# A change to a kernel

A Trainium2 kernel in raw Bass. Each change is traced through the code before it is run; then its result is given, and at the end why.

## The inputs

The reference program's inputs, by name, type and shape:

~~~text
x: float32 [4, 256, 256]
fside_BxS2xS2_0: float32 [4, 256, 256]
ctx_1024: float32 [4, 256, 128]
L0_attn_Wq: float32 [256, 256]
L0_attn_Wk: float32 [256, 256]
L0_attn_Wv: float32 [256, 256]
L0_attn_Wo: float32 [256, 256]
L0_ffn_w_gate: float32 [256, 1024]
L0_ffn_w_up: float32 [256, 1024]
L0_ffn_w_down: float32 [1024, 256]
L1_attn_norm_w: float32 [256]
L1_attn_W_skip: float32 [512, 256]
L1_attn_W_in: float32 [512, 256]
L1_attn_conv_w: float32 [512, 1, 4]
L1_attn_conv_b: float32 [512]
L1_attn_W_d1: float32 [128, 512]
L1_attn_W_d2: float32 [512, 128]
L1_attn_b_d2: float32 [512]
L1_attn_W_Bm: float32 [16, 512]
L1_attn_W_Cm: float32 [16, 512]
L1_attn_A_log: float32 [512, 16]
L1_attn_W_D: float32 [512]
L1_attn_W_out: float32 [256, 512]
L1_xattn_Wq: float32 [128, 128]
L1_xattn_bq: float32 [128]
L1_xattn_Wk: float32 [128, 128]
L1_xattn_bk: float32 [128]
L1_ffn_router_weight: float32 [32, 256]
L1_ffn_w_gate: float32 [32, 256, 96]
L1_ffn_w_up: float32 [32, 256, 96]
L1_ffn_w_down: float32 [32, 96, 256]
L1_ffn_sw_gate: float32 [256, 512]
L1_ffn_sw_up: float32 [256, 512]
L1_ffn_sw_down: float32 [512, 256]
L1_ffn_sgate_w: float32 [256, 1]
~~~

## The kernel

This version passes the check below. Parts that the changes do not touch are left out, as marked.

~~~python
from contextlib import ExitStack, contextmanager
import numpy as np
import concourse.bass as bass
from concourse import mybir
F32 = mybir.dt.float32
BF16 = mybir.dt.bfloat16
F32R = mybir.dt.float32r
ALU = mybir.AluOpType
ACT = mybir.ActivationFunctionType
AX = mybir.AxisListType
P = 128
B, S, D = 4, 256, 256
TT = S // P
# ... lines 14 to 19 left out
EI, NS, R, KC = 512, 16, 128, 4
KE = EI // P
# ... lines 22 to 32 left out
NQ = 4
# ... lines 34 to 39 left out
    def __init__(self, sem, per, lanes=1):
        self.sem, self.steps, self.per = sem, per, per * lanes
    def credit(self, eng, passes=1):
        eng.sem_inc(self.sem, passes * self.per)
    def now(self, eng, i, k, lane=0):
        eng.wait_ge(self.sem, (i + 1) * self.per + lane * self.steps + k + 1)
    def before(self, eng, i, k, lane=0):
# ... lines 47 to 51 left out
def buffers(ctx, nc):
    def sb(name, shape, dt=F32):
        return ctx.enter_context(nc.sbuf_tensor(name, shape, dt))
    def ps(name, banks=1):
        return ctx.enter_context(nc.psum_tensor(name, [P, 512 * banks], F32))
# ... lines 57 to 64 left out
        for sem in self.stale:
# ... lines 66 to 68 left out
        for sem in self.cleared:
            self.nc.release_semaphore(sem)
        self.cleared, self.stale, self.used = [], self.stale + self.used, []
class Norm:
    def __init__(self, ctx, nc):
        sb, _ = buffers(ctx, nc)
        self.nc, self.sems = nc, Semaphores(nc)
        self.X = sb("X", [P, B, TT, D])
# ... lines 77 to 83 left out
        self.half = sb("plus_half", [P, B * TT])
# ... lines 85 to 87 left out
        self.ident = sb("identity", [P, P])
        self.ones = sb("ones", [P, P])
        sem = lambda n: nc.alloc_semaphore(n)
# ... lines 91 to 99 left out
    def statistics(self, eng, r, b):
        with fresh_addresses(self.nc):
            for h in range(TT):
                eng.bn_stats(self.stats[:, b * TT + h, :], self.X[:, b, h, :]).then_inc(self.stats_ready, 1)
    def vector(self, eng, r, beside=None):
# ... lines 105 to 119 left out
    def gpsimd(self, eng, r):
# ... lines 121 to 123 left out
        eng.tensor_scalar(self.ve[:, :], self.mv[:, :, 1], EPS_LN, None, ALU.add).then_inc(self.ve_ready, 1)
# ... lines 125 to 129 left out
    def tensor(self, eng, r, banks, src=None, ready=None, per=1):
# ... lines 131 to 145 left out
    def scalar(self, eng, r, banks, scale=None, after=None):
# ... lines 147 to 158 left out
def split_product(eng, out, terms, start=True, stop=True):
    parts = [(a, b) for sh, sl, mh, ml in terms for a, b in ((sh, mh), (sh, ml), (sl, mh))]
    for s, (a, b) in enumerate(parts):
        mm = eng.matmul(out, a, b, start=(start and s == 0), stop=(stop and s == len(parts) - 1), skip_group_check=True)
    return mm
class SplitX:
    def __init__(self, nm, sb, name):
        self.nm = nm
        self.high, self.low = (sb(f"{name}_x_{n}", [P, KD, T], F32R) for n in ("high", "low"))
        self.high_ready, self.low_ready = (nm.sems.new(f"{name}_x_{n}_ready") for n in ("high", "low"))
    def half(self, k, i):
        return tuple(x[:, k, i * HALF:(i + 1) * HALF] for x in (self.high, self.low))
    def scalar(self, eng, r, b):
        if b % 2:
            at = slice((b - 1) * S, (b + 1) * S)
            eng.wait_ge(self.nm.xnT_ready, r * B + b + 1)
            eng.activation(self.high[:, :, at], self.nm.xnT[:, :, at], ACT.Copy).then_inc(self.high_ready, 1)
# ... lines 176 to 193 left out
    sb, _ = buffers(ctx, nc)
    return {n: (sb(n, shape), nc.alloc_semaphore(f"{n}_loaded")) for n, shape in shapes}
def load_weights(eng, w, dram):
    for name, (tile, sem) in w.items():
        eng.dma_start(tile[(slice(None),) * len(tile.shape)], dram[name]).then_inc(sem, 16)
def attention(nc, nm, w, split, dram):
    with ExitStack() as ctx:
        sb, ps = buffers(ctx, nc)
# ... lines 202 to 210 left out
        rows = sb("a_neg_max_rows", [P, 2, S], F32R)
# ... lines 212 to 219 left out
        sem = lambda n: nm.sems.new(n)
        wq_scaled, masks_in, v_ones, zeroed, ones_r = (sem(f"a_{n}") for n in ("wq_scaled", "masks_in", "v_ones", "zeroed", "ones_r"))
        w_high, w_low = ({e: sem(f"a_{e}_{n}") for e in ("wq", "wk")} for n in ("high", "low"))
        pj_ps, high_r, part_r, v_ps, v_sb, s_ps, mx_r, nt_ps, row_r, t_ps, ex_r = (
            sem(f"a_{n}") for n in ("proj_ps", "high_r", "part_r", "v_ps", "v_sb", "scores_ps", "max_r", "max_ps", "rows_r",
# ... lines 225 to 245 left out
        def _(eng):
            for b in range(B):
                eng.dma_start(nm.X[:, b, :, :], dram["x"][b]).then_inc(nm.x_loaded[b], 16)
# ... lines 249 to 251 left out
        def _(eng):
            nm.sems.clear_stale(eng)
            eng.memset(nm.mhalf[:, :], -0.5).then_inc(nm.consts, 1)
            eng.memset(nm.half[:, :], 0.5).then_inc(nm.consts, 1)
            eng.memset(nm.ones[:, :], 1.0).then_inc(nm.consts, 1)
            eng.memset(nm.ident[:, :], 0.0).then_inc(nm.consts, 1)
# ... lines 258 to 284 left out
        def _(eng):
# ... lines 286 to 300 left out
            def scores(step, pair):
                b, g = step // G, step % G
                eng.wait_ge(part_r, 4 * b + 2 * (g // 2) + 2)
# ... lines 304 to 312 left out
            def turn_max(step):
# ... lines 314 to 316 left out
                else:
                    eng.wait_ge(part_r, 2)
# ... lines 319 to 336 left out
            def values(step):
# ... lines 338 to 341 left out
                else:
                    eng.wait_ge(part_r, 3)
# ... lines 344 to 355 left out
            def turn_out(b):
                eng.wait_ge(nrm_r, G * b + G)
                if b < B - 1:
                    eng.wait_ge(part_r, 4 * (b + 1) + 4 if b == B - 2 else 4 * (b + 2) + 2)
# ... lines 360 to 366 left out
            def project_out(b):
                eng.wait_ge(xo_sb, b + 1)
                if b < B - 2:
                    eng.wait_ge(part_r, 4 * (b + 2) + 3)
# ... lines 371 to 386 left out
            eng.wait_ge(part_r, 1)
# ... lines 388 to 390 left out
            eng.wait_ge(part_r, 4)
            eng.wait_ge(x.low_ready, 2)
            eng.wait_ge(w["wo"][1], 16)
            for step in range(STEPS):
# ... lines 395 to 400 left out
                if b + 1 < B:
                    if g == 0:
                        eng.wait_ge(v_sb, b + 1)
                        eng.wait_ge(part_r, 4 * (b + 1))
                    elif g == 1:
                        eng.wait_ge(v_sb, b + 2)
                    elif g == 2:
                        eng.wait_ge(part_r, 4 * (b + 1) + 2)
                        if b:
                            eng.wait_ge(xo_sb, b)
                    else:
                        eng.wait_ge(part_r, 4 * (b + 1) + 3)
# ... lines 413 to 420 left out
                if g == 0 and b + 1 < B:
                    eng.wait_ge(part_r, 4 * (b + 1) + 1)
# ... lines 423 to 434 left out
        def _(eng):
# ... lines 436 to 439 left out
            def parts(b, n):
                i = 4 * b + n
                eng.wait_ge(high_r, i + 1)
                at = slice(n // 2 * 2, n // 2 * 2 + 2)
                bank = bank_of(b, n)[:, :].rearrange("p (a t) -> p a t", a=2)
                if n % 2 == 0:
                    tile = Q[:, b % 2, at, :]
                    eng.scalar_tensor_tensor(tile, tile.bitcast(F32), masks[:, 0:1], bank, ALU.mult, ALU.add).then_inc(part_r, 1)
                else:
                    eng.tensor_tensor(KL[:, b % 2, at, :], bank, KH[:, b % 2, at, :].bitcast(F32), ALU.subtract).then_inc(part_r, 1)
# ... lines 450 to 473 left out
            def add(b):
                eng.wait_ge(o_ps, b + 1)
                eng.tensor_tensor(nm.X[:, b, :, :], nm.X[:, b, :, :],
                                  PJ[:, :].rearrange("p (h f) -> p h f", h=TT), ALU.add).then_inc(x_added, 1)
                eng.wait_ge(x_added, b + 1)
                nm.statistics(eng, 1, b)
            def weight_amax(b):
# ... lines 481 to 483 left out
                for at, channels in ((slice(0, 2), w["fsT"][0][:, b, :, :]), (slice(2, 3), w["ctxT"][0][:, b, :])):
                    eng.tensor_reduce(w_amax[:, b, at], channels, AX.X, ALU.max, apply_absolute_value=True).then_inc(w_amax_r, 1)
# ... lines 486 to 513 left out
        def _(eng):
            wq, loaded = w["wq"]
            eng.wait_ge(loaded, 16)
            eng.activation(wq[:, :, :], wq[:, :, :], ACT.Copy, scale=HD ** -0.5).then_inc(wq_scaled, 1)
            eng.wait_ge(wq_scaled, 1)
            for name in ("wq", "wk"):
                eng.wait_ge(w[name][1], 16)
                for k in range(KD):
                    eng.activation(twice(wide[name][0], k), once(name, k), ACT.Copy).then_inc(w_high[name], 1)
            eng.wait_ge(nm.consts, 5)
            eng.activation(ones[:, :], nm.ones[:, :], ACT.Copy).then_inc(ones_r, 1)
            nm.scalar(eng, 0, ST, after=x.scalar)
            def high(b, n):
# ... lines 527 to 530 left out
                eng.activation((Q, KH)[n % 2][:, b % 2, n // 2 * 2:n // 2 * 2 + 2, :],
                               bank_of(b, n)[:, :].rearrange("p (a t) -> p a t", a=2), ACT.Copy).then_inc(high_r, 1)
            def keep_v(b):
# ... lines 534 to 536 left out
                eng.activation(V1[:, b % 2, :, :, 0:HD], PJ[:, :].rearrange("p (h n c) -> p h n c", h=TT, c=HD),
                               ACT.Copy).then_inc(v_sb, 1)
            def max_rows(step):
# ... lines 540 to 542 left out
                eng.activation(rows[:, step % 2, :], NT[:, 0:S], ACT.Copy).then_inc(row_r, 1)
# ... lines 544 to 549 left out
            def keep_outT(step):
# ... lines 551 to 553 left out
                eng.activation(aT[:, :], M[:, 0:S], ACT.Copy).then_inc(aT_r, 1)
            def keep_xoT(b):
# ... lines 556 to 558 left out
                eng.activation(xoT[:, :, :], PJ[:, :].rearrange("p (k t) -> p k t", k=KD), ACT.Copy).then_inc(xo_sb, 1)
# ... lines 560 to 582 left out
def quantised(nc, nm, w, dram):
    with ExitStack() as ctx:
        sb, ps = buffers(ctx, nc)
# ... lines 586 to 619 left out
        def _(eng):
            nm.gpsimd(eng, 1)
            for l in lanes:
                rt_r.of(eng, l, 0)
                eng.tensor_tensor(root[:, l, :], ratio[:, l, :], nm.half[:, 0:2], ALU.pow).then_inc(root_r.sem, 1)
            for l in lanes:
                rt2_r.of(eng, l, 0)
                eng.tensor_tensor(root2[:, l, :], ratio2[:, l, :], nm.half[:, 0:1], ALU.pow).then_inc(root2_r.sem, 1)
# ... lines 628 to 684 left out
        def _(eng):
            nm.scalar(eng, 1, K[0])
            nm.load_table(eng, ACT.Silu)
            for l in lanes:
# ... lines 689 to 692 left out
                for k in range(KD):
                    eng.activation(OP[:, l, 2 + k, :], fsT[:, l, k, :], ACT.Copy, scale=s1[:, l, k:k + 1]).then_inc(op_r.sem, 1)
            for l in lanes:
# ... lines 696 to 700 left out
                for r in range(2):
                    eng.activation(diag[:, l, r, :], nm.ident[:, :], ACT.Copy, scale=sc[:, l, r:r + 1]).then_inc(dg_r.sem, 1)
            for l in lanes:
                for o in range(2):
                    tb_r.of(eng, l, o)
                    eng.activation(QT[:, l, 2 * o:2 * o + 2, :], K[l][o][:, :].rearrange("p (k t) -> p k t", k=2),
                                   ACT.Copy, bias=-MAGIC).then_inc(qt_r.sem, 1)
            for l in lanes:
                xsr_r.of(eng, l, 0)
                eng.activation(XS[:, l, :], K[l][0][:, 0:S], ACT.Copy).then_inc(xs_r.sem, 1)
# ... lines 711 to 713 left out
            for l in lanes:
                rs2_r.of(eng, l, 0)
                tp_r.of(eng, l, 1)
                eng.activation(OP2[:, l, 0, :], aa[:, l, :], ACT.Copy, scale=rs2[:, l, 0:1]).then_inc(op2_r.sem, 1)
                eng.activation(OP2[:, l, 1, :], ctxT[:, l, :], ACT.Copy, scale=s2[:, l, 0:1]).then_inc(op2_r.sem, 1)
            for l in lanes:
# ... lines 720 to 725 left out
                for r in range(2):
                    eng.activation(diag2[:, l, r, :], nm.ident[:, :], ACT.Copy, scale=sc2[:, l, 2 + r:3 + r]).then_inc(dg2_r.sem, 1)
# ... lines 728 to 731 left out
            for l in lanes:
                wsr_r.of(eng, l, 0)
                ud_r.of(eng, l, 0)
                eng.activation(WS[:, l, :], K[l][0][:, 0:S], ACT.Copy).then_inc(ws_r.sem, 1)
        @block.vector
        def _(eng):
# ... lines 738 to 753 left out
            for l in lanes:
                for o in range(2):
                    tp_r.of(eng, l, o)
                    eng.tensor_reduce(ra[:, l, 2 * o:2 * o + 2], K[l][o][:, :].rearrange("p (r f) -> p r f", r=2),
                                      AX.X, ALU.max, apply_absolute_value=True).then_inc(ra_r.sem, 1)
# ... lines 759 to 772 left out
            for l in lanes:
# ... lines 774 to 777 left out
                eng.tensor_reduce(am2[:, l, :], aa[:, l, :], AX.X, ALU.max, apply_absolute_value=True).then_inc(am2_r.sem, 1)
# ... lines 779 to 799 left out
            for l in lanes:
                yy_r.of(eng, l, 0)
                ws_r.of(eng, l, 0)
                for h in range(TT):
                    eng.scalar_tensor_tensor(yd[:, l, h, :], K[l][1][:, h * D:(h + 1) * D], sc2[:, l, h:h + 1], WS[:, l, :],
                                             ALU.mult, ALU.mult).then_inc(y_r.sem, 1)
                y_r.of(eng, l, 1)
                eng.tensor_tensor(nm.X[:, l, :, :], nm.X[:, l, :, :], yd[:, l, :, :], ALU.add).then_inc(x_r.sem, 1)
                x_r.of(eng, l, 0)
                nm.statistics(eng, 2, l)
def sparse(nc, nm, w, dram):
    with ExitStack() as ctx:
        sb, ps = buffers(ctx, nc)
# ... lines 813 to 820 left out
        NB = 3
# ... lines 822 to 840 left out
        def _(eng):
            nm.tensor(eng, 2, OUT)
            def gates(q, j):
                u, at = 4 * q + j, (4 * (q % 2) + j) * P
                if u >= NB:
                    eng.wait_ge(sg_r, u - NB + 1)
                    eng.wait_ge(h_r, u - NB + 1)
                for bank, name, c in ((GP[u % NB], "f_gate", g_ps), (UP[u % NB], "f_up", u_ps)):
                    split_product(eng, bank[:, :], [
                        (w[name + "_high"][:, k, at:at + P], w[name + "_low"][:, k, at:at + P],
                         *x.half(k, q // 2)) for k in range(KD)]).then_inc(c, 1)
            def downs(q):
                for j in range(4):
# ... lines 854 to 859 left out
                    for t in range(NT):
                        rows = slice(t * P, (t + 1) * P)
# ... lines 862 to 873 left out
        def _(eng):
            nm.scalar(eng, 2, OUT, after=x.scalar)
            def highs(q):
                for j in range(4):
# ... lines 878 to 880 left out
                    eng.activation(HH[:, q % 2, j, :], HS[:, j, :], ACT.Copy).then_inc(hh_r, 1)
            for q in range(STEPS):
                for j in range(4):
# ... lines 884 to 887 left out
                    eng.activation(SG[:, u % 2, :], GP[u % NB][:, :], ACT.Silu).then_inc(sg_r, 1)
# ... lines 889 to 896 left out
        def _(eng):
# ... lines 898 to 904 left out
            def add(i):
                eng.wait_ge(o_ps, 2 * i + 2)
                for n in range(2):
                    b = 2 * i + n
                    eng.tensor_tensor(nm.X[:, b, :, :], nm.X[:, b, :, :], OUT[n][:, :].rearrange("p (h f) -> p h f", h=TT),
                                      ALU.add).then_inc(x_added, 1)
# ... lines 911 to 914 left out
            for q in range(STEPS):
                for j in range(4):
# ... lines 917 to 921 left out
                    eng.tensor_tensor(H[:, j, :], SG[:, u % 2, :], UP[u % NB][:, :], ALU.mult).then_inc(h_r, 1)
# ... lines 923 to 927 left out
                for j, (a, b) in enumerate(((0, 2), (5, 3), (2, 5), (4, 3))):
                    eng.tensor_tensor(W1[:, j, :], C[:, a, :], C[:, b, :], ALU.add).then_inc(w1_r, 1)
                for j, (a, b, op) in enumerate(((W1[:, 0, :], C[:, 4, :], ALU.add), (W1[:, 1, :], C[:, 0, :], ALU.subtract),
                                                (C[:, 1, :], W1[:, 2, :], ALU.subtract), (W1[:, 3, :], C[:, 1, :], ALU.add))):
# ... lines 932 to 939 left out
            add(1)
            statistics(1)
def scan_inputs(nc, nm, w, dram, keep):
    with ExitStack() as ctx:
        sb, ps = buffers(ctx, nc)
        NT = B * TT
        sq, ss, ms, rms = (sb(f"m_{n}", [P, NT]) for n in ("rstd_sq", "mean_sq", "mean_sq_eps", "rms"))
        XR = sb("m_xr", [P, B, TT, D])
# ... lines 948 to 962 left out
        IN, SK = [ps(f"m_in{n}") for n in range(2)], [ps(f"m_skip{n}") for n in range(2)]
        D2 = [ps(f"m_d2_{n}") for n in range(2)]
        D1, BC = ps("m_d1_ps"), ps("m_bc_ps")
        sem = lambda n: nm.sems.new(n)
# ... lines 967 to 976 left out
        def half(t, e, i):
# ... lines 978 to 981 left out
        def _(eng):
            for i in range(2):
                bc_r.now(eng, i, 0)
                at = slice(i * HALF, (i + 1) * HALF)
                eng.dma_start(keep.c_dram[:, at], bc[NS:2 * NS, at]).then_inc(bc_out, 16)
                eng.wait_ge(bc_out, 16 * (i + 1))
                if i == 0:
                    for m in range(2):
                        keep.load_c(eng, m)
        @block.gpsimd
        def _(eng):
# ... lines 993 to 999 left out
            eng.tensor_scalar(ms[:, :], ss[:, :], EPS_LN, None, ALU.add).then_inc(ms_ready, 1)
# ... lines 1001 to 1008 left out
            eng.tensor_tensor(nm.X[:, :, :, :], nm.X[:, :, :, :], nm.XN[:, :, :, :], ALU.add)
            nm.sems.clear_stale(eng)
        @block.tensor
        def _(eng):
# ... lines 1013 to 1018 left out
            with eng.Fori(0, 2) as i:
                eng.wait_ge(x.low_ready, i + 1)
                for e in range(KE):
                    for bank, name, out_c, used in ((IN[e % 2], "m_in", in_ps, cin_r), (SK[e % 2], "m_skip", sk_ps, gt_r)):
                        (used.now(eng, i, e - 2) if e >= 2 else used.before(eng, i, e + 2))
                        cols = slice(e * P, (e + 1) * P)
                        split_product(eng, bank[:, :], [
                            (w_high[name][:, k, cols], w_low[name][:, k, cols], half(x.high, k, i), half(x.low, k, i))
                            for k in range(KD)]).then_inc(out_c.sem, 1)
            with eng.Fori(0, 2) as i:
                d1_r.before(eng, i, 0)
                for e in range(KE):
                    x2_r.now(eng, i, e)
                    mm = eng.matmul(D1[:, :], w["m_d1"][0][:, e, :], half(keep.x2, e, i), start=(e == 0), stop=(e == KE - 1))
                mm.then_inc(d1_ps.sem, 1)
                bt_r.before(eng, i, 1)
                for e in range(KE):
                    with fresh_addresses(nc):
                        mm = eng.matmul(BC[0:2 * NS, :], w["m_bc"][0][:, e, :], half(keep.x2, e, i), start=(e == 0),
# ... lines 1038 to 1052 left out
                for k in range(2 * NBLK):
                    mm = eng.transpose(BC[:, k * NS:(k + 1) * NS],
                                       b_parts[:, k, :, :].bitcast(F32).rearrange("p g t -> p (g t)"), nm.ident[0:NS, 0:NS])
                mm.then_inc(bt_ps.sem, 1)
        @block.scalar
        def _(eng):
# ... lines 1059 to 1061 left out
            eng.activation(keep.A[:, :], a_log, ACT.Exp).then_inc(a_ready, 1)
            for e in range(KE):
                eng.activation(keep.skip[:, e, :], nm.ident[:, :], ACT.Copy, scale=w_d[:, e:e + 1])
            eng.wait_ge(w["m_wide"][1], 16)
            for n, name in enumerate(("m_in", "m_skip")):
                eng.activation(w_high[name][:, :, :], w["m_wide"][0][:, n, :, :], ACT.Copy).then_inc(w_high_ready, 1)
            nm.scalar(eng, 3, D2, norm_w, after=x.scalar)
            nm.load_table(eng, ACT.Silu)
            with eng.Fori(0, 2) as i:
                for e in range(KE):
                    in_ps.now(eng, i, e)
                    (cv_r.now(eng, i, e - 2) if e >= 2 else cv_r.before(eng, i, e + 2))
                    eng.activation(cin[:, e % 2, :, KC - 1:], IN[e % 2][:, :].rearrange("p (b t) -> p b t", b=2),
                                   ACT.Copy).then_inc(cin_r.sem, 1)
                    sk_ps.now(eng, i, e)
                    eng.activation(half(keep.gate, e, i), SK[e % 2][:, :], ACT.Silu).then_inc(gt_r.sem, 1)
                    if e:
                        cv_r.now(eng, i, e - 1)
                        eng.activation(half(keep.x2, e - 1, i), cv[:, (e - 1) % 2, :, :].rearrange("p b t -> p (b t)"),
                                       ACT.Silu, bias=conv_b[:, e - 1:e]).then_inc(x2_r.sem, 1)
                cv_r.now(eng, i, KE - 1)
                eng.activation(half(keep.x2, KE - 1, i), cv[:, (KE - 1) % 2, :, :].rearrange("p b t -> p (b t)"),
                               ACT.Silu, bias=conv_b[:, KE - 1:KE]).then_inc(x2_r.sem, 1)
            with eng.Fori(0, 2) as i:
                d1_ps.now(eng, i, 0)
                d2_ps.before(eng, i, 3)
                eng.activation(d1[:, :], D1[:, :], ACT.Copy).then_inc(d1_r.sem, 1)
                bc_ps.now(eng, i, 0)
                eng.activation(bc[:, bass.ds(i * HALF, HALF)], BC[0:2 * NS, :], ACT.Copy).then_inc(bc_r.sem, 1)
                bc_r.now(eng, i, 0)
                bt_ps.before(eng, i, 0)
                with fresh_addresses(nc):
                    eng.activation(b_parts[:, :, 0, :], b_rows(i), ACT.Copy).then_inc(bh_r.sem, 1)
# ... lines 1095 to 1106 left out
                for n in range(2):
                    turned = BC[:, n * NBLK * NS:(n + 1) * NBLK * NS].rearrange("p (k q n) -> p q k n", k=NBLK, q=NQ)
                    with fresh_addresses(nc):
                        eng.activation(keep.bT[:, bass.ds(2 * i + n, 1), :, :, :].rearrange("p a q k n -> p (a q) k n"), turned,
                                       ACT.Copy).then_inc(bt_r.sem, 1)
        @block.vector
        def _(eng):
# ... lines 1114 to 1125 left out
            eng.tensor_scalar(keep.A[:, :], keep.A[:, :], -1.0, None, ALU.mult).then_inc(a_ready, 1)
            def relu_z(i, e):
                d2_ps.now(eng, i, e)
                az_r.now(eng, i, e)
                eng.tensor_scalar(half(keep.delta, e, i), D2[e % 2][:, :], b_d2[:, e:e + 1], 0.0, ALU.add, ALU.max)\
                   .then_inc(rz_r.sem, 1)
            def delta(i, e):
                lz_r.now(eng, i, e)
                rz_r.now(eng, i, e)
                eng.tensor_tensor(half(keep.delta, e, i), half(keep.delta, e, i), lz[:, e % 2, :], ALU.add).then_inc(dl_r.sem, 1)
            with eng.Fori(0, 2) as i:
                for e in range(KE):
# ... lines 1138 to 1141 left out
                    for q in range(1, KC):
                        tap_r.now(eng, i, 3 * e + q - 1)
                        eng.scalar_tensor_tensor(cv[:, e % 2, :, :], cin[:, e % 2, :, q:q + S],
                                                 conv_w[:, e * KC + q:e * KC + q + 1], cv[:, e % 2, :, :],
                                                 ALU.mult, ALU.add).then_inc((cv_r if q == KC - 1 else tap_r).sem, 1)
# ... lines 1147 to 1155 left out
class Keep:
    def __init__(self, ctx, nc, w):
        sb, _ = buffers(ctx, nc)
        self.x2, self.gate = sb("m_x2T", [P, KE, T]), sb("m_gateT", [P, KE, T])
        self.delta = sb("m_deltaT", [P, KE, T])
        self.A = sb("m_A", [P, KE * NS])
        self.skip = sb("m_skip_diag", [P, KE, P])
        n = NS // NQ
        rows = sb("m_C", [P, 2, 2, n, S])
        third = w["m_wide"][0][:, :, :, :].rearrange("p a k e -> p (a k e)").rearrange("p (q n t) -> p q n t", q=2, n=n)
        self.C = [rows[:, 0, :, :, :], rows[:, 1, :, :, :], third]
        self.bT = sb("m_bT", [P, B, NQ, NBLK, n])
        self.c_in = [nc.alloc_semaphore(f"m_c_in{i}") for i in range(3)]
        self.c_dram = nc.dram_tensor("c_scratch", (NS, T), F32, kind="Internal").ap()
    def load_c(self, eng, m):
        n, b, half = NS // NQ, m // 2, m % 2
        rows = self.c_dram[2 * half * n:2 * (half + 1) * n, b * S:(b + 1) * S].rearrange("(q n) t -> q n t", q=2)
        eng.dma_start(self.C[m % 3], rows[None, :, :, :].to_broadcast((P, 2, n, S))).then_inc(self.c_in[m % 3], 16)
def scan(nc, nm, w, dram, keep):
    with ExitStack() as ctx:
        sb, ps = buffers(ctx, nc)
        NN = NS // NQ
        UNITS, SLOTS, PAIRS = B * KE * NQ, B * KE, B * KE * NQ // 2
        NB, ND, LAG, AHEAD = 6, 3, 5, 3
        dec = sb("m_decay", [P, ND, NN, S])
        hb = sb("m_h", [P, NB, NN, S])
        M = sb("m_b_diag", [P, 2, NQ, NBLK, TB * NN], F32R)
        ST = sb("m_dxT", [P, KE, NBLK, 2, P], F32R)
        comb = sb("m_comb", [P, TB])
        room = nm.XN[:, :, :, :].rearrange("p b h f -> p (b h f)")
        dx = room[:, 0:2 * S].rearrange("p (r t) -> p r t", r=2)
# ... lines 1187 to 1198 stand in the diff
        @block.sync
        def _(eng):
            eng.dma_start(comb[:, :], dram["comb"]).then_inc(comb_in, 16)
            keep.load_c(eng, 2)
            for m in range(3, 2 * B):
                b, half = (m - 3) // 2, (m - 3) % 2
                eng.wait_ge(p_r, (b * KE + KE - 1) * 2 + half + 1)
                keep.load_c(eng, m)
        @block.scalar
        def _(eng):
            def repeat(p):
                eng.wait_ge(dx_r, p + 1)
                if p >= 2:
                    eng.wait_ge(tp_r, p - 1)
                eng.activation(twice[:, p % 2, :, :, :],
                               dx[:, p % 2, :].rearrange("p (k t) -> p k t", t=TB)[:, :, None, :].to_broadcast((P, NBLK, 2, TB)),
                               ACT.Copy).then_inc(twice_r, 1)
            def high(p):
                eng.wait_ge(tp_r, p + 1)
                if p >= KE:
                    eng.wait_ge(u_r, NQ * (p - KE) + NQ)
                eng.activation(ST[:, p % KE, :, 0, :], TP[:, :].rearrange("p (k e) -> p k e", k=NBLK), ACT.Copy).then_inc(high_r, 1)
            def decays(k):
                b, e, q = at(k)
                if k >= ND:
                    eng.wait_ge(h_r, k - ND + 1)
                for n in range(NN):
# ... lines 1226 to 1231 stand in the diff
            decays(0)
            repeat(2)
            high(1)
            decays(1)
            high(2)
            decays(2)
            for k in range(3, UNITS):
                slot, q = (k - 3) // NQ, (k - 3) % NQ
                if q == 0 and slot + AHEAD < SLOTS:
                    repeat(slot + AHEAD)
# ... lines 1242 to 1247 stand in the diff
                b, e = p // KE, p % KE
                at_b = slice(b * S, (b + 1) * S)
                if p >= 2:
                    eng.wait_ge(twice_r, p - 1)
                eng.tensor_tensor(dx[:, p % 2, :], keep.delta[:, e, at_b], keep.x2[:, e, at_b], ALU.mult).then_inc(dx_r, 1)
            def diagonals(b, half):
                if b >= 2:
                    eng.wait_ge(u_r, (b - 2) * KE * NQ + (KE - 1) * NQ + 2 * half + 2)
                n = 2 * NBLK
                values = keep.bT[:, b, 2 * half:2 * half + 2, :, :].rearrange("p q k n -> p (q k) n")
                eng.tensor_tensor(M[:, b % 2, 2 * half:2 * half + 2, :, :].rearrange("p q k (t n) -> p (q k) t n", n=NN),
                                  values[:, :, None, :].to_broadcast((P, n, TB, NN)),
                                  comb[:, None, :, None].to_broadcast((P, n, TB, NN)), ALU.mult).then_inc(m_r, 1)
            product(0)
            product(1)
            eng.wait_ge(comb_in, 16)
            diagonals(0, 0)
            product(2)
            diagonals(0, 1)
            product(3)
            for j in range(PAIRS):
                b, e, q = at(2 * j)
                m = 2 * b + q // 2
                eng.wait_ge(h_r, 2 * j + 2)
                if e == 0:
                    eng.wait_ge(keep.c_in[m % 3], 16 * (m // 3) + 16)
                at_h = slice(2 * j % NB, 2 * j % NB + 2)
                eng.tensor_tensor(hb[:, at_h, :, :], hb[:, at_h, :, :], keep.C[m % 3], ALU.mult).then_inc(p_r, 1)
                if q == 0 and j // 2 + 4 < SLOTS:
                    product(j // 2 + 4)
                if b + 1 < B and j % 8 in (2, 4):
                    diagonals(b + 1, j % 8 // 2 - 1)
            nm.sems.clear_stale(eng)
        @block.vector
        def _(eng):
            def low(p):
                eng.wait_ge(high_r, p + 1)
                eng.tensor_tensor(ST[:, p % KE, :, 1, :], TP[:, :].rearrange("p (k e) -> p k e", k=NBLK),
# ... lines 1286 to 1300 stand in the diff
                eng.wait_ge(u_r, k + 1)
                if k >= NB:
                    eng.wait_ge(y_r, (k - NB) // 2 + 1)
                inputs = U[k % 2][:, :].rearrange("p (t n) -> p n t", n=NN)
                for n in range(NN):
                    h = eng.tensor_tensor_scan(hb[:, k % NB, n, :], dec[:, k % ND, n, :], inputs[:, n, :], 0.0, ALU.mult, ALU.add)
                h.then_inc(h_r, 1)
            for p in range(AHEAD):
                low(p)
            for k in range(UNITS):
                slot, q = k // NQ, k % NQ
                scans(k)
                if q == 3 and slot + AHEAD < SLOTS:
# ... lines 1314 to 1328 stand in the diff
            eng.wait_ge(w["m_out"][1], 16)
            def turn(p):
                eng.wait_ge(twice_r, p + 1)
                if p:
                    eng.wait_ge(low_r, p)
                for k in range(NBLK):
                    mm = eng.transpose(TP[:, k * P:(k + 1) * P], twice[:, p % 2, k, :, :].rearrange("p g t -> p (g t)"),
                                       nm.ident[:, :])
                mm.then_inc(tp_r, 1)
            def inputs(k):
                b, e, q = at(k)
                if k >= 2:
                    eng.wait_ge(h_r, k - 1)
                if q == 0:
                    eng.wait_ge(low_r, k // NQ + 1)
                if e == 0 and q % 2 == 0:
                    eng.wait_ge(m_r, 2 * b + q // 2 + 1)
                for t in range(NBLK):
                    for a in range(2):
                        mm = eng.matmul(U[k % 2][:, t * TB * NN:(t + 1) * TB * NN], ST[:, e, t, a, :], M[:, b % 2, q, t, :],
                                        start=(a == 0), stop=(a == 1))
# ... lines 1350 to 1375 stand in the diff
                slot, q = k // NQ, k % NQ
# ... lines 1377 to 1389 stand in the diff
        scan_inputs(nc, nm, w, dram, keep)
        nm.sems.next_phase()
        scan(nc, nm, w, dram, keep)
def context_attention(nc, nm, w, dram):
    with ExitStack() as ctx:
        sb, ps = buffers(ctx, nc)
        qkT = sb("c_qkT", [P, B, 2, S])
        nmax, sums, rs = sb("c_neg_max", [P, B, TT]), sb("c_sums", [P, B, TT]), sb("c_rsums", [P, B, TT])
        E, AN = sb("c_exp", [P, B, TT, S]), sb("c_probs", [P, B, TT, S])
        AT = sb("c_probsT", [P, B, KD, S])
        BANK = [ps(f"c_bank{b}") for b in range(B)]
        LN = [ps(f"c_ln{n}") for n in range(2)]
        q_ps, e_ps, t_ps, o_ps, qk_sb, ex, at_sb, mx, rs_r, an_r, x_added = (
            nm.sems.new(f"c_{n}") for n in ("qk_ps", "energy_ps", "turned_ps", "out_ps", "qk_sb", "exp", "probsT", "max",
                                            "rsums", "probs", "x_added"))
        qk = w["x_qk"][0]
        block = ctx.enter_context(nc.Block())
        @block.gpsimd
        def _(eng):
            nm.gpsimd(eng, 4)
            nm.sems.clear_stale(eng)
        @block.tensor
        def _(eng):
# ... lines 1413 to 1426 left out
            for b in range(B):
                eng.wait_ge(an_r, TT * (b + 1))
                for h in range(TT):
                    for k in range(KD):
                        mm = eng.transpose(BANK[b][:, k * S + h * P:k * S + (h + 1) * P], AN[:, b, h, k * P:(k + 1) * P],
                                           nm.ident[:, :])
# ... lines 1433 to 1443 left out
        def _(eng):
# ... lines 1445 to 1455 left out
            for b in range(B):
                eng.wait_ge(t_ps, b + 1)
                eng.activation(AT[:, b, :, :], BANK[b][:, :].rearrange("p (k t) -> p k t", k=KD), ACT.Copy).then_inc(at_sb, 1)
        @block.vector
        def _(eng):
            def maxima():
                for b in range(B):
                    eng.wait_ge(e_ps, b + 1)
                    eng.tensor_reduce(nmax[:, b, :], BANK[b][:, :].rearrange("p (h t) -> p h t", h=TT), AX.X, ALU.max,
# ... lines 1465 to 1472 left out
            for b in range(B):
                eng.wait_ge(o_ps, b + 1)
                eng.tensor_tensor(nm.X[:, b, :, :], nm.X[:, b, :, :], BANK[b][:, :].rearrange("p (h f) -> p h f", h=TT),
                                  ALU.add).then_inc(x_added, 1)
                eng.wait_ge(x_added, b + 1)
                nm.statistics(eng, 5, b)
def experts(nc, nm, w, dram, out):
    with ExitStack() as ctx:
        sb, ps = buffers(ctx, nc)
# ... lines 1482 to 1496 left out
        GP, UP = [ps(f"e_gate{n}") for n in range(2)], [ps(f"e_up{n}") for n in range(2)]
        OUT = [ps(f"e_out{n}") for n in range(4)]
        sem = lambda n: nm.sems.new(n)
# ... lines 1500 to 1523 left out
        def _(eng):
# ... lines 1525 to 1543 left out
            for b in range(B):
                eng.wait_ge(done, b + 1)
                eng.dma_start(out[b].rearrange("(h p) f -> p h f", p=P), nm.X[:, b, :, :]).then_inc(stored, 16)
# ... lines 1547 to 1565 left out
        def _(eng):
# ... lines 1567 to 1577 left out
            def turn_shares():
                eng.wait_ge(sh_r, 2)
                for t in range(NT):
                    mm = eng.transpose(OUT[2 + t // 4][0:NR, (t % 4) * P:(t % 4 + 1) * P], SH[:, t, :], nm.ident[:, :])
                mm.then_inc(sht_ps, 1)
            def down(r, h, ready, start=False, stop=False):
                ready()
                at = slice(2 * KD * P, None)
                for t in range(HT):
                    n = h * HT + t
                    rows = slice(t * P, (t + 1) * P)
                    mm = split_product(eng, OUT[n // 2][:, (n % 2) * D:(n % 2 + 1) * D],
                                       [(AH[:, h, rows], AL[:, h, rows], WH[:, r, at], WL[:, r, at])],
                                       start=(start and n % 2 == 0), stop=stop)
                mm.then_inc(dn.sem, 1)
            def chunks(i, slots, first, last):
                for u in range(2 * slots):
# ... lines 1595 to 1603 left out
                    for bank, at, cnt in ((GP[h], 0, g_ps), (UP[h], KD * P, u_ps)):
                        cols = lambda k: slice(at + k * P, at + (k + 1) * P)
                        split_product(eng, bank[:, :], [(WH[:, r, cols(k)], WL[:, r, cols(k)], *x.half(k, h))
# ... lines 1607 to 1619 left out
        def _(eng):
            for c in act:
                c.credit(eng)
            def high_weights(i, r, first):
# ... lines 1624 to 1628 left out
                eng.activation(WH[:, r % RING, :], W[:, r % RING, :], ACT.Copy).then_inc(wh_r.sem, 1)
# ... lines 1630 to 1637 left out
            for n in range(2):
                eng.wait_ge(sht_ps, 1)
                eng.activation(SHT[:, n * HALF:(n + 1) * HALF], OUT[2 + n][0:NR, :], ACT.Copy).then_inc(sht_r, 1)
            def high(i, u, ac, free):
                ac()
                free()
                eng.activation(AH[:, u % 2, :], AC[:, u % 2, :], ACT.Copy).then_inc(ah_r.sem, 1)
# ... lines 1645 to 1659 left out
        def _(eng):
# ... lines 1661 to 1676 left out
            eng.tensor_reduce(nmax[:, :], lg[:, :, 0:NX], AX.X, ALU.max, negate=True).then_inc(nmx_r, 1)
# ... lines 1678 to 1688 left out
            eng.tensor_reduce(tot[:, :], SH0[:, :, :], AX.X, ALU.add).then_inc(tot_r, 1)
# ... lines 1690 to 1713 left out
            for b in range(B):
                dn.now(eng, LAST, b // 2)
                eng.tensor_tensor(nm.X[:, b, :, :], nm.X[:, b, :, :], OUT[b][:, :].rearrange("p (h f) -> p h f", h=TT),
                                  ALU.add).then_inc(done, 1)
def build(nc, dram, out, upto=99):
    with ExitStack() as ctx:
        nm = Norm(ctx, nc)
# ... lines 1721 to 1739 left out
def layout(i):
# ... lines 1741 to 1765 left out
        "m_out": tiles(i["L1_attn_W_out"].T),
# ... lines 1767 to 1773 left out
    gate = experts(i["L1_ffn_w_gate"], i["L1_ffn_sw_gate"])
# ... lines 1775 to 1791 left out
~~~

## The check

Each version is built for the chip and then run in the instruction-level simulator with its race detector on. The run must end, and the outputs must be finite and agree with the reference within bounds. A version can fail by a data race, a semaphore race, a deadlock, NaN or inf, wrong values, a read of memory that it has not written, or a refusal by the build. The simulator fills memory that was never written with NaN and refuses most reads of bytes that still belong to an earlier tile.

## Change 1, to the kernel above

~~~diff
--- before.py
+++ after.py
@@ -1187,12 +1187,15 @@
         twice = room[:, 2 * S:6 * S].rearrange("p (r k g t) -> p r k g t", r=2, k=NBLK, g=2)
         yT = nm.xnT[:, :, :].rearrange("p r (e t) -> p r e t", e=KE)
         U = [ps(f"m_u{n}", 2) for n in range(2)]
-        Y = [ps(f"m_y_ps{n}") for n in range(2)]
-        O, TP = ps("m_out_ps"), ps("m_dxT_ps")
+        YS, YO, TP = ps("m_y_parts", 2), ps("m_y_out"), ps("m_dxT_ps")
+        y_parts = sb("m_y_parts_sb", [P, 2, 2, S])
+        swap = sb("m_swap", [P, P])
+        Y, O = YO[:, 0:S], YO[:, S:2 * S]
         sem = lambda n: nm.sems.new(n)
         dec_r, u_r, h_r, p_r, y_r, m_r = (sem(f"m_{n}_r") for n in ("decay", "u", "h", "p", "y", "diag"))
         dx_r, twice_r, high_r, low_r, tp_r = (sem(f"m_{n}") for n in ("dx_r", "dx_twice", "dxT_high", "dxT_low", "dxT_ps_r"))
         yT_r, o_r, x_r, comb_in = (sem(f"m_{n}") for n in ("yT_r", "o_r", "x_r", "comb_in"))
+        part_r, whole_r, swapped = (sem(f"m_{n}") for n in ("y_part_r", "y_whole_r", "y_swap_r"))
         block = ctx.enter_context(nc.Block())
         def at(k):
             return k // (KE * NQ), k // NQ % KE, k % NQ
@@ -1226,6 +1229,15 @@
                     s = e * NS + q * NN + n
                     a = eng.activation(dec[:, k % ND, n, :], keep.delta[:, e, b * S:(b + 1) * S], ACT.Exp, scale=keep.A[:, s:s + 1])
                 a.then_inc(dec_r, 1)
+            def parts(slot):
+                eng.wait_ge(y_r, 2 * slot + 2)
+                if slot >= 2:
+                    eng.wait_ge(whole_r, slot - 1)
+                eng.activation(y_parts[:, slot % 2, :, :], YS[:, :].rearrange("p (n t) -> p n t", n=2)[:, :, 0:S],
+                               ACT.Copy).then_inc(part_r, 1)
+            for n in range(2):
+                op = eng.activation(swap[:, n * P // 2:(n + 1) * P // 2], nm.ident[:, (1 - n) * P // 2:(2 - n) * P // 2], ACT.Copy)
+            op.then_inc(swapped, 1)
             repeat(0)
             repeat(1)
             high(0)
@@ -1242,6 +1254,10 @@
                 if q == 2 and slot + AHEAD < SLOTS:
                     high(slot + AHEAD)
                 decays(k)
+                if k % NQ == 1 and k // NQ >= 2:
+                    parts(k // NQ - 2)
+            parts(SLOTS - 2)
+            parts(SLOTS - 1)
         @block.gpsimd
         def _(eng):
             def product(p):
@@ -1286,15 +1302,14 @@
                                   ST[:, p % KE, :, 0, :].bitcast(F32), ALU.subtract).then_inc(low_r, 1)
             def gated(slot):
                 b, e = slot // KE, slot % KE
-                eng.wait_ge(y_r, 2 * slot + 2)
+                eng.wait_ge(whole_r, slot + 1)
                 if e == 0 and b >= 2:
-                    eng.wait_ge(o_r, b - 1)
-                eng.tensor_tensor(yT[:, b % 2, e, :], Y[e % 2][:, 0:S], keep.gate[:, e, b * S:(b + 1) * S],
+                    eng.wait_ge(o_r, TT * (b - 1))
+                eng.tensor_tensor(yT[:, b % 2, e, :], Y, keep.gate[:, e, b * S:(b + 1) * S],
                                   ALU.mult).then_inc(yT_r, 1)
-            def add(b):
-                eng.wait_ge(o_r, b + 1)
-                eng.tensor_tensor(nm.X[:, b, :, :], nm.X[:, b, :, :], O[:, :].rearrange("p (h f) -> p h f", h=TT),
-                                  ALU.add).then_inc(x_r, 1)
+            def add(b, h):
+                eng.wait_ge(o_r, TT * b + h + 1)
+                eng.tensor_tensor(nm.X[:, b, h, :], nm.X[:, b, h, :], O, ALU.add).then_inc(x_r, 1)
             def scans(k):
                 b, e, q = at(k)
                 eng.wait_ge(dec_r, k + 1)
@@ -1314,15 +1329,16 @@
                     low(slot + AHEAD)
                 if q == 1 and slot >= 2:
                     gated(slot - 2)
-                if q == 0 and slot >= KE + 2 and slot % KE == 2:
-                    add(slot // KE - 1)
+                if q == 3 and slot > KE and slot % KE in (1, 2):
+                    add(slot // KE - 1, slot % KE - 1)
             gated(SLOTS - 2)
             gated(SLOTS - 1)
             for b in range(B - 1):
-                eng.wait_ge(x_r, b + 1)
+                eng.wait_ge(x_r, TT * (b + 1))
                 nm.statistics(eng, 4, b)
-            add(B - 1)
-            eng.wait_ge(x_r, B)
+            for h in range(TT):
+                add(B - 1, h)
+            eng.wait_ge(x_r, TT * B)
             nm.statistics(eng, 4, B - 1)
         @block.tensor
         def _(eng):
@@ -1350,26 +1366,37 @@
                 mm.then_inc(u_r, 1)
             def sums(j):
                 b, e, q = at(2 * j)
-                slot = b * KE + e
-                if q == 0:
-                    if slot >= 2:
-                        eng.wait_ge(yT_r, slot - 1)
-                    eng.matmul(Y[e % 2][:, 0:S], keep.skip[:, e, :], keep.x2[:, e, b * S:(b + 1) * S], start=True, stop=False)
+                if q == 0 and b * KE + e:
+                    eng.wait_ge(part_r, b * KE + e)
                 eng.wait_ge(p_r, j + 1)
                 for m in range(2):
                     for n in range(NN):
-                        mm = eng.matmul(Y[e % 2][:, 0:S], nm.ident[:, :], hb[:, (2 * j + m) % NB, n, :],
-                                        start=False, stop=(q + m == NQ - 1 and n == NN - 1))
+                        for r in range(2):
+                            rows = slice(64 * r, 64 * (r + 1))
+                            out = slice(64 * ((r + n) % 2), 64 * ((r + n) % 2 + 1))
+                            mm = eng.matmul(YS[out, n % 2 * 512:n % 2 * 512 + S], nm.ident[rows, rows],
+                                            hb[rows, (2 * j + m) % NB, n, :], start=(q + m == 0 and n < 2),
+                                            stop=(q + m == NQ - 1 and n >= NN - 2), skip_group_check=True)
                 mm.then_inc(y_r, 1)
-            def out_product(b):
-                eng.wait_ge(yT_r, KE * b + KE)
+            def whole(slot):
+                b, e = slot // KE, slot % KE
+                if slot:
+                    eng.wait_ge(yT_r, slot)
                 if b:
-                    eng.wait_ge(x_r, b)
-                for h in range(TT):
-                    for e in range(KE):
-                        mm = eng.matmul(O[:, h * D:(h + 1) * D], yT[:, b % 2, e, h * P:(h + 1) * P], w["m_out"][0][:, e, :],
-                                        start=(e == 0), stop=(e == KE - 1))
+                    eng.wait_ge(x_r, TT * (b - 1) + min(e + 1, TT))
+                eng.matmul(Y, keep.skip[:, e, :], keep.x2[:, e, b * S:(b + 1) * S], start=True, stop=False)
+                eng.wait_ge(part_r, slot + 1)
+                eng.matmul(Y, nm.ident[:, :], y_parts[:, slot % 2, 0, :], start=False, stop=False)
+                eng.matmul(Y, swap[:, :], y_parts[:, slot % 2, 1, :], start=False, stop=True).then_inc(whole_r, 1)
+            def out_product(b, h):
+                eng.wait_ge(yT_r, min(KE * b + KE + h, SLOTS))
+                if TT * b + h:
+                    eng.wait_ge(x_r, TT * b + h)
+                for e in range(KE):
+                    mm = eng.matmul(O, yT[:, b % 2, e, h * P:(h + 1) * P], w["m_out"][0][:, e, :],
+                                    start=(e == 0), stop=(e == KE - 1))
                 mm.then_inc(o_r, 1)
+            eng.wait_ge(swapped, 1)
             for p in range(AHEAD):
                 turn(p)
             for k in range(UNITS):
@@ -1377,13 +1404,18 @@
                 inputs(k)
                 if q == 1 and slot + AHEAD < SLOTS:
                     turn(slot + AHEAD)
+                if q == 1 and slot >= 2:
+                    whole(slot - 2)
                 if k >= LAG and (k - LAG) % 2 == 0:
                     sums((k - LAG) // 2)
-                if q == 2 and slot >= KE + 1 and slot % KE == 1:
-                    out_product(slot // KE - 1)
+                if q == 3 and slot > KE and slot % KE in (1, 2):
+                    out_product(slot // KE - 1, slot % KE - 1)
+            whole(SLOTS - 2)
             sums(PAIRS - 2)
             sums(PAIRS - 1)
-            out_product(B - 1)
+            whole(SLOTS - 1)
+            for h in range(TT):
+                out_product(B - 1, h)
 def selective_scan(nc, nm, w, dram):
     with ExitStack() as ctx:
         keep = Keep(ctx, nc, w)
~~~

### Trace

1. The diff by hunk:
 - Allocation: `Y` (2 banks) and `O` (1 bank) become `YS` (2 banks) and `YO` (1 bank, `Y` = columns 0:256, `O` = 256:512). New SBUF `y_parts` and `swap`; new semaphores `part_r`, `whole_r`, `swapped`.
 - Scalar: `parts(slot)` copies `YS` into `y_parts[:, slot % 2]`; two activations fill `swap`; `parts` is called at `k % NQ == 1`, plus two calls at the end.
 - Vector: `gated` waits on `whole_r`; `add(b, h)` works per half, so `o_r` and `x_r` count by `TT`.
 - Tensor: `sums` uses 64-row tiles into `YS`; `whole(slot)` adds skip and both parts into `Y`; `out_product(b, h)` works per half.

2. Space. PSUM: `U` takes 2×2 banks, `YS` 2, `YO` 1 and `TP` 1, which is 8, as before. SBUF grows by 2·2·256·4 = 4096 bytes plus 512. The other weights are left out, so the total cannot be formed. `y_parts` and `swap` have distinct names.

3. Arithmetic of `sums`. NN = 4. For n=0, r=0: rows 0–63 go to output 0–63 of bank 0; r=1: 64–127 to 64–127 of bank 0. For n=1, r=0: rows 0–63 go to output 64–127 of bank 1; r=1: 64–127 to 0–63 of bank 1. n=2 and n=3 repeat these. `nm.ident[rows, rows]` is a 64×64 identity. Bank 0 therefore holds the even-n sum in place, and bank 1 the odd-n sum with halves exchanged. `swap` takes columns 64:128 of the identity, then 0:64, so it is a symmetric exchange and `whole` turns bank 1 back. Skip, even and odd parts give the former sum.

4. Do the flags lose a partial sum? `start=(q + m == 0 and n < 2)` fires four times per slot: bank 0 low, bank 0 high, bank 1 high, bank 1 low. The Trainium skill's PSUM page says a first matmul clears bits over one bank and only the quadrants it writes, so none clears another's. n=2 and 3, and all of q+m = 1..3, accumulate. `stop` covers the last n=2, 3. Closed.

5. Can two row tiles collide in a bank? Bank 0 low is written only by r=0, bank 0 high only by r=1; bank 1 low only by r=1, high only by r=0. Each bank × quadrant belongs to one row tile. The PSUM page's measured collision is for row tiles in the same bank × quadrant, though it also quotes a broader bank-wide warning for row tiles. On the measured rule this is clean; the broader wording leaves a residual risk.

6. `YS` handoff. `y_r` rises once per `sums`, two per slot, so `parts` waiting `2 * slot + 2` sees slot 0 at 2 and slot 15 at 32. The next slot's `sums` waits `part_r >= b * KE + e`; slot 1 waits 1, slot 15 waits 15. Scalar reading and tensor writing do not overlap. `y_parts` reuse at slot 2 waits `whole_r >= 1`, which is `whole(0)`. Closed. The `parts` read spans two banks in one ScalarE instruction with a three-dimensional pattern, which is legal.

7. `Y` and `O` share one bank, so does vector reading one half meet tensor writing the other?
 - `out_product(0,0)` runs at slot 5, q=3, after `whole(3)` at q=1. It waits `yT_r >= 4`, so `gated(3)` has finished reading `Y`.
 - `whole(4)` at slot 6 waits `x_r >= 2*0 + min(1,2) = 1`, so `add(0,0)` has read `O`.
 - `out_product(0,1)` at slot 6 waits `yT_r >= 5` and `x_r >= 1`.
 - `whole(5)` at slot 7 waits `x_r >= 2`. `whole(6)` has 2 as well.
 - Between wholes, `yT_r >= slot` covers the single `Y`.
 The two groups never interleave on the tensor queue: `whole` issues all three matmuls in a row, and `out_product` four. A start clears bits and not data, so the other half's finished values survive. Closed.

8. `yT` reuse. At b=2, `gated(8)` waits `o_r >= 2`, both halves of `out_product(0)`, issued at slots 5 and 6, while `gated(8)` runs at slot 10. At b=3 the count is 4. Closed.

9. Does the middle of the loop deadlock? Take slot s, k = 4s+1. The tensor queue has `inputs(k)`, `turn(s+3)`, `whole(s-2)`, `sums(2s-2)`.
 - `turn(s+3)` needs `repeat(s+3)`, which the scalar loop issues at 4s+3, after `decays(4s+2)`; that needs `h_r >= 4s`. On the way is `parts(s-2)`, needing `y_r >= 2s-2`: `sums(2s-3)`, issued at 4s-1. It also needs `whole(s-4)`. All are earlier.
 - `turn` also needs `low(s+2)`, on vector at 4s-1, which needs `high(s+2)`, on scalar at 4s+1 before `parts`. That needs `turn(s+2)`, already issued.
 - `whole(s-2)` then needs `parts(s-2)` and `gated(s-3)`, both reached.
 - `gated(s-2)` follows `scans(4s+1)` on vector; `scans(4s+1)` needs `inputs`, `decays` and `y_r >= 2s-2`, all before it.
 - At 4s+2, `scans` needs `y_r >= 2s-1`, given by `sums(2s-2)` whose `p_r` needs only `h_r >= 4s-2`.
 - At 4s+3, `add` follows `low`, and `out_product` at that k needs `gated(s-2)`, done at 4s+1.
 No cycle.

10. The tail. In the loop, wholes 0..13 and sums 0..29 run. `whole(14)` needs `part_r >= 15`; `parts(14)` needs `y_r >= 30`, met by `sums(29)`, and `whole_r >= 13`. It also needs `yT_r >= 14` and `x_r >= 6`, met at slots 15 and 14. `sums(30)` waits `part_r >= 15`. `whole(15)` needs `yT_r >= 15`, and `gated(14)` needs only `whole(14)`. `parts(15)` needs 32 and `whole_r >= 14`. `out_product(3,0)` waits `min(16,16)`, and `(3,1)` waits `min(17,16) = 16` with `x_r >= 7`. Vector adds wait `o_r` 7 and 8; the last statistics wait `x_r >= 8`. Counts agree.

11. Remaining edges. `swap` is read only after `eng.wait_ge(swapped, 1)`; the increment sits on the second activation, and the ScalarE queue is strict FIFO by the skill's PSUM page. `hb` slots are freed by `y_r`, on the last of 16 tiled matmuls; the TensorE page says matmuls end in program order, even packed ones. `swapped`, `part_r` and `whole_r` each have one producer and rising values, so no wait is ambiguous. `gated` and `add` each read one PSUM operand with one SBUF tensor. `comb`, `M` and `ST` paths are untouched.

12. Weighing. No fault was found. The riskiest new access is the pair of row tiles writing bank 0 or bank 1 at once; `out = slice(64 * ((r + n) % 2), ...)` with bank `n % 2` keeps each bank × quadrant to one row tile. The next is the shared `YO` bank, closed by the `yT_r` and `x_r` waits. The unseen SBUF total is a smaller doubt. The forecast is a pass.

Verdict before the run: it passes the check (chance of passing: 77 in 100).

### Result

The version passed the check.

## Why change 1 passed

A near version failed with a data race:

~~~text
PsumBankConflict: PSUM bank conflict (core 0): DVE READ(m_y_out) and the earlier PE WRITE(m_y_out) both use PSUM bank 6, partitions 0-31, and nothing orders them: the earlier instruction is PE instruction #2205 and engine DVE is only synchronized with PE instructions through #2204.
Prior Instruction I-6288 :  PE Matmult wait:S[m_yT_r]>=4 out=[dt.float32@m_y_out_set:[[512, 128], [1, 256]]] in=[dt.float32@m_x2T_set+256:[[4096, 128], [1, 256]], dt.float32@m_skip_diag_set:[[512, 128], [1, 128]]] start_tensor_calc=True stop_tensor_calc=False tile_size=(128, 128) tile_position=(0, 0) 
[cut]
~~~

From that version to this one (the hunks that bear on the fault; 4 others are left out):

~~~diff
--- before.py
+++ after.py
@@ -1331,6 +1330,6 @@
                 if q == 1 and slot >= 2:
                     gated(slot - 2)
-                if q == 0 and slot >= KE + 2 and slot % KE >= 2:
-                    add(slot // KE - 1, slot % KE - 2)
+                if q == 3 and slot > KE and slot % KE in (1, 2):
+                    add(slot // KE - 1, slot % KE - 1)
             gated(SLOTS - 2)
             gated(SLOTS - 1)
@@ -1385,4 +1383,6 @@
                 if slot:
                     eng.wait_ge(yT_r, slot)
+                if b:
+                    eng.wait_ge(x_r, TT * (b - 1) + min(e + 1, TT))
                 eng.matmul(Y, keep.skip[:, e, :], keep.x2[:, e, b * S:(b + 1) * S], start=True, stop=False)
                 eng.wait_ge(part_r, slot + 1)
@@ -1390,6 +1390,5 @@
                 eng.matmul(Y, swap[:, :], y_parts[:, slot % 2, 1, :], start=False, stop=True).then_inc(whole_r, 1)
             def out_product(b, h):
-                if h == 0:
-                    eng.wait_ge(yT_r, KE * b + KE)
+                eng.wait_ge(yT_r, min(KE * b + KE + h, SLOTS))
                 if TT * b + h:
                     eng.wait_ge(x_r, TT * b + h)
@@ -1406,9 +1405,9 @@
                 if q == 1 and slot + AHEAD < SLOTS:
                     turn(slot + AHEAD)
+                if q == 1 and slot >= 2:
+                    whole(slot - 2)
                 if k >= LAG and (k - LAG) % 2 == 0:
                     sums((k - LAG) // 2)
-                if q == 0 and slot >= 2:
-                    whole(slot - 2)
-                if q == 2 and slot >= KE + 1 and slot % KE in (1, 2):
+                if q == 3 and slot > KE and slot % KE in (1, 2):
                     out_product(slot // KE - 1, slot % KE - 1)
             whole(SLOTS - 2)
~~~

It could break most easily in `YO`: `Y` and `O` are halves of one PSUM bank, so vector reading `O` must not meet tensor writing `Y`. The PSUM page makes a TensorE write beside a VectorE read of one bank × quadrant an error, even at disjoint columns. That page and the message give the deciding rule.

The near version lacked the `x_r` wait in `whole`. The named write waits `S[m_yT_r]>=4` and reads `m_x2T_set+256`, so it is the skip matmul of `whole(4)` (b=1, e=0). Its partner is likely `add(0, 0)`: there both stood at slot 6, q=0, and the skip matmul of `whole(4)` waited only for `gated(3)`. Vector was ordered with PE only through #2204, likely the end of `inputs(24)`, awaited by `scans(24)`.

Here `eng.wait_ge(x_r, TT * (b - 1) + min(e + 1, TT))` makes `whole(4)` wait `x_r >= 1`, which `add(0, 0)` posts. `whole(5)` and later wholes of that b wait 2. The calls moved to match: `out_product` and `add` at slot 5, q=3, `whole(4)` at slot 6, q=1, so the wait is met without a cycle. In the other direction, `min(KE * b + KE + h, SLOTS)` holds `out_product(0, 1)` until `gated(4)` has read `Y`.

The trace in hindsight. Step 7 decided it: it asked whether the halves of the shared bank meet and closed that with the `x_r` and `yT_r` waits, the place where the near version failed.

Step 9 has one false "only": "whose `p_r` needs only `h_r >= 4s-2`". At e == 0 that pool pass also waits `keep.c_in[m % 3]`. No cycle follows: the m=4 load waits `p_r >= 8`, while its first use is at j=16.

The other recounted numbers agree. The SBUF total of step 2 rests on left-out lines; the build accepted it. The simulator accepted the row tiles of step 5. Whether the chip tolerates two row tiles in different quadrants of one bank stays open, not run.

To carry over. When two results move into one PSUM bank, check that each tensor write to one half waits for the vector read of the other half, in both directions and at the first slot where the calls meet.
